# Ordering repairs in the raw-Bass graph-layer kernel: Pool constant setup, the projection loop's bank hand-off, and the spacer after register waits

A Trainium2 kernel in raw Bass, reviewed for correctness before it was run.

## The reference

~~~python
import numpy as np
import jax
import jax.numpy as jnp
def _softmax(x, axis=-1):
    return jax.nn.softmax(x, axis=axis)
def _gelu(x):
    return jax.nn.gelu(x, approximate=True)
def _silu(x):
    return jax.nn.silu(x)
def _sigmoid(x):
    return jax.nn.sigmoid(x)
def _layernorm(x, axis=-1, eps=1e-05):
    m = jnp.mean(x, axis=axis, keepdims=True)
    v = jnp.var(x, axis=axis, keepdims=True)
    return (x - m) / jnp.sqrt(v + eps)
def _scatter_add(tgt, idx, src, axis=0):
    return tgt.at[idx].add(src)
def _segment_sum(src, seg, n):
    return jax.ops.segment_sum(src, seg, n)
kernel_name = 'mk_adj_resnorm_d1_adj_r2_369131'
def setup_inputs(seed: int=0):
    np.random.seed(seed)
    _w = jnp.asarray
    def _rec_inputs():
        import jax
        import jax.numpy as jnp
        _gk = jax.random.key(seed)
        x = -9.806e-05 + 1 * jax.random.normal(jax.random.fold_in(_gk, 1), (8192, 128), jnp.float32)
        _a = jax.random.bernoulli(jax.random.fold_in(_gk, 2), 0.00195312, (8192, 8192))
        _a = jnp.logical_or(_a, jnp.swapaxes(_a, -1, -2))
        _a = jnp.logical_or(_a, jnp.eye(8192, dtype=bool))
        _af = _a.astype(jnp.float32)
        _af = _af * jax.random.uniform(jax.random.fold_in(_gk, 3), (8192, 8192), jnp.float32, 0.05, 1)
        adj = _af
        return (x, adj)
    x, adj = _rec_inputs()
    def _L0_gnn_setup():
        import jax, jax.numpy as jnp
        import numpy as np
        def _lap_mul(A, x):
            d = 1.0 / jnp.sqrt(jnp.sum(A, axis=-1))
            return d[:, None] * (A @ (d[:, None] * x))
        key = jax.random.key(seed)
        k1, k2, k3, k4, k5, k6 = jax.random.split(key, 6)
        N, D_IN, D_OUT = (2048, 128, 128)
        x = jax.random.normal(k1, (N, D_IN), dtype=jnp.float32)
        A = jax.random.uniform(k2, (N, N), dtype=jnp.float32)
        s1 = 1.0 / np.sqrt(D_IN)
        W1 = jax.random.uniform(k3, (D_IN, D_OUT), minval=-s1, maxval=s1, dtype=jnp.float32)
        b1 = jax.random.uniform(k4, (D_OUT,), minval=-s1, maxval=s1, dtype=jnp.float32)
        W2 = jax.random.uniform(k5, (D_IN, D_OUT), minval=-s1, maxval=s1, dtype=jnp.float32)
        b2 = jax.random.uniform(k6, (D_OUT,), minval=-s1, maxval=s1, dtype=jnp.float32)
        return {'x': x, 'A': A, 'W1': W1, 'b1': b1, 'W2': W2, 'b2': b2, 'sigma': 1, 'k': 4}
    _L0_gnn_all = _L0_gnn_setup()
    _L0_gnn_in = {k: v for k, v in _L0_gnn_all.items() if k in ('W1', 'b1', 'W2', 'b2')}
    del _L0_gnn_all
    return {'x': x, 'adj': adj, 'L0_gnn_W1': _L0_gnn_in['W1'], 'L0_gnn_b1': _L0_gnn_in['b1'], 'L0_gnn_W2': _L0_gnn_in['W2'], 'L0_gnn_b2': _L0_gnn_in['b2']}
def reference(x, adj, L0_gnn_W1, L0_gnn_b1, L0_gnn_W2, L0_gnn_b2):
    import jax
    import jax.numpy as jnp
    def _L0_gnn_ref(x, A, W1, b1, W2, b2, sigma, k):
        import jax, jax.numpy as jnp
        import numpy as np
        def _lap_mul(A, x):
            d = 1.0 / jnp.sqrt(jnp.sum(A, axis=-1))
            return d[:, None] * (A @ (d[:, None] * x))
        z = _lap_mul(A, x) @ W1 + b1
        z = jax.nn.leaky_relu(z, negative_slope=0.1)
        sq = jnp.sum(z * z, axis=-1)
        d2 = sq[:, None] + sq[None, :] - 2.0 * (z @ z.T)
        d2 = jnp.maximum(d2, 0.0)
        S = jnp.sqrt(d2 + 1e-10)
        S = jnp.exp(-S / (2.0 * sigma))
        order = jnp.argsort(-S, axis=-1)
        ranks = jnp.argsort(order, axis=-1)
        S = jnp.where(ranks < k, S, 0.0)
        A2 = S + A
        out = _lap_mul(A2, x) @ W2 + b2
        return out
    x = _layernorm(x + _L0_gnn_ref(x, adj, L0_gnn_W1, L0_gnn_b1, L0_gnn_W2, L0_gnn_b2, 1, 4), axis=-1)
    return x
_drawn_inputs = setup_inputs
def setup_inputs(seed=0):
    import zlib
    import numpy as np
    out = dict(_drawn_inputs(seed))
    spreads = {}
    factors = {}
    for name, (base, spread) in spreads.items():
        noise = np.random.default_rng([zlib.crc32(name.encode()), seed]).standard_normal(out[name].shape)
        drawn = base * np.exp(spread * noise) if base else spread * noise
        out[name] = jnp.asarray(drawn.astype(out[name].dtype))
    for name, factor in factors.items():
        out[name] = (out[name] * factor).astype(out[name].dtype)
    return out
~~~

## The kernel before

This version failed with a data race:

~~~text
RaceCondition: Serialization hazard (Pool instruction with Q7 core 4 writing SBUF partitions 64-79 then Pool instruction with Q7 core 0 writing SBUF partitions 64-79): the earlier instruction is Pool instruction #10 and engine Pool is only synchronized with Pool instructions through #8 when the current instruction issues; two Q7 cores both reading, or both writing, the same 16 SBUF partitions at the same time can corrupt data and hang the Pool engine (seen on trn2 hardware). Make the Pool engine wait for the earlier instruction's completion before it issues the current one.
Earlier instruction:
I-4826 :  PL TensorScalarAffineSelect out=[dt.float32@ident_set:[[128, 128], [1, 128]]] in=[R[Pool_val_1065353216_4827], dt.float32@ident_set:[[128, 128], [1, 128]]] base=0 pattern=[[-1, 128]] channel_multiplier=1 compare_op=AluOpType.not_equal fill_value=nan  update:S[neg_step]++1
Current instruction:
I-4830 :  PL Memset out=[dt.bfloat16@negsel_set+8192:[[128, 1], [1, 128]]] mode=Const constant=49024  update:S[neg_step]++1
~~~

~~~python
from contextlib import ExitStack
import concourse.bass as bass
from concourse import mybir
P = 128
N = 8192
D = 128
NB = N // P
SB = 1024
NS = N // SB
BS = SB // P
CH = 512
HB = BS // 2
RING = 3
TOPK = 4
EPS_D2 = 1e-10
EPS_LN = 1e-5
ALU = mybir.AluOpType
ACT = mybir.ActivationFunctionType
AX = mybir.AxisListType
F32 = mybir.dt.float32
BF16 = mybir.dt.bfloat16
U32 = mybir.dt.uint32
TILES_A = NS * NS
TILES_B = NS * (NS - 1) // 2
C0 = TILES_A + TILES_B
QB = NS * (NS + 1) // 2
QC = QB + TILES_B
def gnn_kernel(nc, at, xt, x, w1, b1, w2, b2, out, q_dram):
    with ExitStack() as ctx:
        def sb(name, shape, dt=F32):
            return ctx.enter_context(nc.sbuf_tensor(name, shape, dt))
        def sem(name):
            return ctx.enter_context(nc.semaphore(name))
        ring = sb("ring", [P, RING, BS, SB])
        Y = sb("Y", [P, NB, D])
        U = sb("U", [P, N])
        sqp = sb("sqp", [P, N], BF16)
        ystage = sb("ystage", [P, 2, HB, D])
        ptmp = sb("ptmp", [P, 2, CH])
        part = sb("part", [P, SB])
        rsum = sb("rsum", [P, SB])
        diag = sb("diag", [P, BS, P])
        ztmp = sb("ztmp", [P, CH])
        xts = sb("xts", [P, 2, CH])
        ident = sb("ident", [P, P])
        ones = sb("ones", [P, P])
        negsel = sb("negsel", [P, P], BF16)
        w2s = sb("w2s", [P, D])
        b1s = sb("b1s", [P, 1])
        b2b = sb("b2b", [P, 1, D])
        rn = sb("rn", [P, NB])
        dn = sb("dn", [P, NB])
        sqn = sb("sqn", [P, NB])
        d2n = sb("d2n", [P, NB])
        mhalf = sb("mhalf", [P, NB])
        top8 = sb("top8", [P, 2, 8])
        idx8 = sb("idx8", [P, 2, 8], U32)
        gidx = sb("gidx", [P, 2, TOPK], U32)
        stat = sb("stat", [P, 4, BS])
        w1s = diag[:, 0, :]
        b2r = diag[0:1, 1, :]
        zsq, resid = part, rsum
        rows = [ring[:, q, :, :].rearrange("p b i -> p (b i)") for q in range(2)]
        zst = rsum[:, 0:2 * P].rearrange("p (q i) -> p q i", q=2)
        topv = part[:, 0:NB * TOPK].rearrange("p (b k) -> p b k", k=TOPK)
        S = part[:, NB * TOPK:2 * NB * TOPK].rearrange("p (b k) -> p b k", k=TOPK)
        topi = part[:, 2 * NB * TOPK:3 * NB * TOPK].bitcast(U32).rearrange("p (b k) -> p b k", k=TOPK)
        acc, gsum, xin, obuf, osq, gath = (U[:, t * SB:(t + 1) * SB] for t in range(6))
        gsum, xin, obuf, osq = (v.rearrange("p (b d) -> p b d", b=BS) for v in (gsum, xin, obuf, osq))
        G = gath.rearrange("p (q k d) -> p q k d", q=2, k=TOPK)
        ps = ctx.enter_context(nc.psum_tensor("ps", [P, 8, CH], F32))
        PROD, BC, SQ, SMALL = 0, 2, 4, 6
        half_sem = [sem(f"half_sem{s}") for s in range(2 * RING)]
        half_loaded = sem("half_loaded")
        consts_in = sem("consts_in")
        const_step = sem("const_step")
        neg_step = sem("neg_step")
        xt_sem = [sem(f"xt_sem{q}") for q in range(2)]
        proj_done = sem("proj_done")
        proj_used = sem("proj_used")
        staged = [sem(f"staged{h}") for h in range(2)]
        w0_used = sem("w0_used")
        chunk_done = [sem(f"chunk_done{c}") for c in range(2)]
        evicted = [sem(f"evicted{c}") for c in range(2)]
        added = [sem(f"added{c}") for c in range(2)]
        part_done = sem("part_done")
        row_step = sem("row_step")
        rnat_done = sem("rnat_done")
        rn_copied = sem("rn_copied")
        d_ready = sem("d_ready")
        y_ready = sem("y_ready")
        u_done = sem("u_done")
        diag_ready = sem("diag_ready")
        bc_done = sem("bc_done")
        z_step = sem("z_step")
        zsq_ready = sem("zsq_ready")
        sq_done = sem("sq_done")
        sqn_copied = sem("sqn_copied")
        split_step = sem("split_step")
        z_staged = sem("z_staged")
        scores_done = sem("scores_done")
        banks_free = sem("banks_free")
        max_done = sem("max_done")
        row_free = sem("row_free")
        top_kept = sem("top_kept")
        dist_step = sem("dist_step")
        root_done = sem("root_done")
        s_ready = sem("s_ready")
        deg_step = sem("deg_step")
        d2_ready = sem("d2_ready")
        q_ready = sem("q_ready")
        q_stored = sem("q_stored")
        gidx_ready = sem("gidx_ready")
        g_sem = [sem(f"g_sem{q}") for q in range(2)]
        g_step = sem("g_step")
        turned = sem("turned")
        x_loaded = sem("x_loaded")
        ln_step = sem("ln_step")
        rstd_ready = sem("rstd_ready")
        out_stored = sem("out_stored")
        Z_OPS, SPLIT_OPS, LN_OPS = 6, 5, 11
        def products_before(n):
            if n >= TILES_A:
                return QB + n - TILES_A
            i, r = divmod(n, NS)
            return i * (i + 1) // 2 + max(0, r - (NS - 1 - i))
        def over(column, n):
            return column.rearrange("p (b a) -> p b a", a=1).to_broadcast([P, BS, n])
        def plain(engine):
            engine.wait_ge(const_step, 1)
        x_rows = x.rearrange("(i b p) d -> i p b d", b=BS, p=P)
        out_rows = out.rearrange("(i b p) d -> i p b d", b=BS, p=P)
        block = ctx.enter_context(nc.Block())
        @block.sync
        def _(sp):
            for dst, src in ((w1s, w1), (w2s[:, :], w2), (b1s[:, :], b1), (b2r, b2)):
                sp.dma_start(dst, src).then_inc(consts_in, 16)
            def pass_on(slot, h, turn):
                sp.wait_ge(half_sem[2 * slot + h], turn * 16 + 16)
                sp.sem_inc(half_loaded, 1)
            tiles = [(i, r) for i in range(NS) for r in range(NS)]
            tiles += [(NS - 1 - m, r) for m in range(1, NS) for r in range(m)]
            for n, (i, r) in enumerate(tiles):
                slot = n % RING
                if n >= RING:
                    sp.wait_ge(part_done, min(n - RING + 1, TILES_A))
                    if products_before(n - RING + 1):
                        sp.wait_ge(chunk_done[1], products_before(n - RING + 1))
                for h in range(2):
                    sp.dma_start(ring[:, slot, h * HB:(h + 1) * HB, :],
                                 at[i * NS + r, :, h * HB:(h + 1) * HB, :]).then_inc(half_sem[2 * slot + h], 16)
                    if n:
                        pass_on((n - 1) % RING, h, (n - 1) // RING)
            for h in range(2):
                pass_on((C0 - 1) % RING, h, (C0 - 1) // RING)
            def tile_c(c, t, g):
                slot, before = (C0 + t) % RING, (C0 + t - 1) % RING
                sp.wait_ge(chunk_done[1], c + (QC - RING + 1))
                for h in range(2):
                    sp.dma_start(ring[:, slot, h * HB:(h + 1) * HB, :],
                                 at[c, :, h * HB:(h + 1) * HB, :]).then_inc(half_sem[2 * slot + h], 16)
                    if not (isinstance(c, int) and c == 0):
                        pass_on(before, h, g + (C0 + t - 1) // RING)
            tile_c(0, 0, 0)
            sp.wait_ge(row_free, 2 + NB)
            tile_c(1, 1, 0)
            tile_c(2, 2, 0)
            with sp.Fori(1, NS * NS // RING) as g:
                for t in range(RING):
                    tile_c(g * RING + t, t, g)
            tile_c(NS * NS - 1, 0, NS * NS // RING)
            for h in range(2):
                pass_on((C0 + NS * NS - 1) % RING, h, (C0 + NS * NS - 1) // RING)
        @block.tensor
        def _(pe):
            def project(s0, w):
                with pe.Fori(0, NB // (2 * HB)) as g:
                    for q in range(2):
                        pe.wait_ge(xt_sem[q], g * 16 + (s0 // 2 * 16 + 16))
                        if s0 + q:
                            pe.wait_ge(proj_used, g * 2 + (s0 + q))
                        for b in range(HB):
                            mm = pe.matmul(ps[:, BC + q, b * D:(b + 1) * D], xts[:, q, b * P:(b + 1) * P],
                                           w, start=True, stop=True)
                        mm.then_inc(proj_done, 1)
            def product(q, n):
                for c in range(2):
                    if not (isinstance(q, int) and q == 0):
                        pe.wait_ge(evicted[c], q)
                    for b in range(BS):
                        if c == 0 and b % HB == 0:
                            pe.wait_ge(half_loaded, n * 2 + (1 + b // HB))
                            pe.wait_ge(staged[b // HB], q + 1)
                        mm = pe.matmul(ps[:, PROD + c, :], ystage[:, b // HB, b % HB, :],
                                       ring[:, n % RING, b, c * CH:(c + 1) * CH],
                                       start=(b == 0), stop=(b == BS - 1))
                        if c == 1 and b == HB - 1:
                            mm.then_inc(w0_used, 1)
                    mm.then_inc(chunk_done[c], 1)
            def spread_d(f):
                pe.wait_ge(diag_ready, f + 1)
                if f:
                    pe.wait_ge(z_step, Z_OPS * f)
                for c in range(2):
                    mm = pe.matmul(ps[:, BC + c, :], ones[:, :],
                                   diag[:, c * HB:(c + 1) * HB, :].rearrange("p b i -> p (b i)"),
                                   start=True, stop=True)
                mm.then_inc(bc_done, 1)
            def squares(f):
                pe.wait_ge(zsq_ready, f + 1)
                if f:
                    pe.wait_ge(split_step, SPLIT_OPS * f)
                    pe.wait_ge(sqn_copied, f)
                for c in range(2):
                    pe.matmul(ps[:, SQ + c, :], ones[:, :], zsq[:, c * CH:(c + 1) * CH], start=True, stop=True)
                for b in range(BS):
                    mm = pe.matmul(ps[:, SMALL, b:b + 1], zsq[:, b * P:(b + 1) * P], ones[:, 0:1],
                                   start=True, stop=True)
                mm.then_inc(sq_done, 1)
            pe.wait_ge(const_step, 2)
            pe.wait_ge(consts_in, 64)
            pe.matmul(ps[:, SMALL, 0:D], ones[0:1, :], b2r, start=True, stop=True).then_inc(proj_done, 1)
            project(0, w1s)
            pe.wait_ge(proj_used, 1)
            for i in range(NS):
                q0 = i * (i + 1) // 2
                if i:
                    with pe.Fori(0, i) as k:
                        product(k + q0, k + (NS * i + NS - 1 - i))
                pe.wait_ge(row_step, NS * (i + 1))
                if i:
                    pe.wait_ge(rn_copied, i)
                for b in range(BS):
                    mm = pe.matmul(ps[:, SMALL, b:b + 1], rsum[:, b * P:(b + 1) * P], ones[:, 0:1],
                                   start=True, stop=True)
                mm.then_inc(rnat_done, 1)
                product(q0 + i, NS * i + NS - 1)
            pe.wait_ge(proj_used, 1 + NB // HB)
            spread_d(0)
            pe.wait_ge(rn_copied, NS)
            for m in range(1, NS):
                q0 = QB + m * (m - 1) // 2
                with pe.Fori(0, m) as k:
                    product(k + q0, k + (q0 - QB + TILES_A))
                squares(m - 1)
                spread_d(m)
            pe.wait_ge(z_step, Z_OPS * NS - 1)
            project(NB // HB, w2s[:, :])
            squares(NS - 1)
            pe.wait_ge(split_step, SPLIT_OPS * NS)
            with pe.Fori(0, NB // 2) as g:
                for q in range(2):
                    pe.wait_ge(z_staged, g * 2 + (q + 1))
                    for cc in range(NS):
                        pair = 2 * (cc % 2)
                        pe.wait_ge(banks_free, g * (2 * NS) + (NS * q + cc + 1))
                        for c in range(2):
                            cols = slice((2 * cc + c) * CH, (2 * cc + c + 1) * CH)
                            pe.matmul(ps[:, pair + c, :], zst[:, q, :], U[:, cols], start=True, stop=False)
                            mm = pe.matmul(ps[:, pair + c, :], negsel[:, :], sqp[:, cols], start=False, stop=True)
                        mm.then_inc(scores_done, 1)
            pe.wait_ge(banks_free, 2 + NS * NB)
            with pe.Fori(0, NS) as i:
                with pe.Fori(0, NS) as r:
                    product(i * NS + r + QC, i * NS + r + C0)
                for c in range(2):
                    pe.wait_ge(added[c], i * NS + (QC + NS))
                pe.wait_ge(ln_step, i * LN_OPS)
                for b in range(BS):
                    mm = pe.transpose(ps[:, BC + b // HB, (b % HB) * P:(b % HB + 1) * P],
                                      acc[:, b * P:(b + 1) * P], ident[:, :])
                mm.then_inc(turned, 1)
        @block.scalar
        def _(act):
            def load_xt(s, q):
                act.dma_start(xts[:, q, :], xt[:, bass.ds(s * CH, CH)]).then_inc(xt_sem[q], 16)
            def keep_projection(s, q):
                act.wait_ge(proj_done, s + 2)
                act.activation(Y[:, bass.ds((s % (NB // HB)) * HB, HB), :].rearrange("p b d -> p (b d)"),
                               ps[:, BC + q, :], ACT.Copy).then_inc(proj_used, 1)
            def stage(q, j, h):
                if not (isinstance(q, int) and q == 0):
                    act.wait_ge(chunk_done[1] if h else w0_used, q)
                act.activation(ystage[:, h, :, :], Y[:, bass.ds(j * BS + h * HB, HB), :],
                               ACT.Copy).then_inc(staged[h], 1)
            def evict(q, c):
                act.wait_ge(chunk_done[c], q + 1)
                if not (isinstance(q, int) and q == 0):
                    act.wait_ge(added[c], q)
                act.activation(ptmp[:, c, :], ps[:, PROD + c, :], ACT.Copy).then_inc(evicted[c], 1)
            def step(q, j):
                for h in range(2):
                    evict(q - 1, h)
                    stage(q, j, h)
            def first(q, j):
                for h in range(2):
                    stage(q, j, h)
            def flush(q):
                for c in range(2):
                    evict(q, c)
            load_xt(0, 0)
            load_xt(1, 1)
            act.wait_ge(proj_done, 1)
            act.activation(b2b[:, 0, :], ps[:, SMALL, 0:D], ACT.Copy).then_inc(proj_used, 1)
            with act.Fori(0, NB // HB // 2) as g:
                for q in range(2):
                    keep_projection(g * 2 + q, q)
                    load_xt((g * 2 + (q + 2)) % (NB // HB), q)
            for i in range(NS):
                q0 = i * (i + 1) // 2
                if i:
                    first(q0, 0)
                if i > 1:
                    with act.Fori(1, i) as k:
                        step(k + q0, k)
                act.wait_ge(rnat_done, i + 1)
                act.activation(rn[:, i * BS:(i + 1) * BS], ps[:, SMALL, 0:BS], ACT.Copy).then_inc(rn_copied, 1)
                if i:
                    flush(q0 + i - 1)
                act.wait_ge(y_ready, i + 1)
                first(q0 + i, i)
                flush(q0 + i)
            def square(f):
                act.wait_ge(z_step, Z_OPS * (f + 1))
                if f:
                    act.wait_ge(sq_done, f)
                act.activation(zsq[:, :], U[:, (NS - 1 - f) * SB:(NS - f) * SB],
                               ACT.Square).then_inc(zsq_ready, 1)
            def keep_squares(f):
                act.wait_ge(sq_done, f + 1)
                act.activation(sqn[:, (NS - 1 - f) * BS:(NS - f) * BS], ps[:, SMALL, 0:BS],
                               ACT.Copy).then_inc(sqn_copied, 1)
            act.wait_ge(row_step, NS * NS)
            for m in range(1, NS):
                q0 = QB + m * (m - 1) // 2
                first(q0, NS - m)
                square(m - 1)
                if m > 1:
                    with act.Fori(1, m) as k:
                        step(k + q0, k + (NS - m))
                flush(q0 + m - 1)
                keep_squares(m - 1)
            for h in range(2):
                act.wait_ge(staged[h], QC)
            square(NS - 1)
            with act.Fori(0, NB // HB // 2 - 1) as g:
                for q in range(2):
                    keep_projection(g * 2 + (q + NB // HB), q)
                    load_xt(g * 2 + (q + 2), q)
            for q in range(2):
                keep_projection(2 * NB // HB - 2 + q, q)
            keep_squares(NS - 1)
            act.wait_ge(split_step, SPLIT_OPS * NS)
            act.sem_inc(banks_free, 2)
            with act.Fori(0, NB // 2) as g:
                for q in range(2):
                    act.wait_ge(row_free, g * 2 + (q + 1))
                    for cc in range(NS):
                        act.wait_ge(scores_done, g * (2 * NS) + (NS * q + cc + 1))
                        act.activation(rows[q][:, cc * SB:(cc + 1) * SB],
                                       ps[:, 2 * (cc % 2):2 * (cc % 2) + 2, :].rearrange("p c i -> p (c i)"),
                                       ACT.Copy).then_inc(banks_free, 1)
            act.wait_ge(dist_step, 2)
            act.activation(S, topv, ACT.Sqrt).then_inc(root_done, 1)
            act.wait_ge(root_done, 1)
            act.activation(S, S, ACT.Exp, scale=-0.5).then_inc(s_ready, 1)
            for j in range(NS):
                act.wait_ge(q_ready, j + 1)
                act.dma_start(q_dram[j * SB:(j + 1) * SB, :].rearrange("(b p) d -> p b d", p=P),
                              Y[:, j * BS:(j + 1) * BS, :]).then_inc(q_stored, 16)
            with act.Fori(0, NS) as i:
                first(i * NS + QC, (i + 1) % NS)
                with act.Fori(1, NS) as r:
                    step(i * NS + r + QC, (i + 1 + r) % NS)
                flush(i * NS + (QC + NS - 1))
            act.wait_ge(q_stored, 16 * NS)
        @block.vector
        def _(dve):
            with dve.Fori(0, NS) as i:
                for first in (True, False):
                    def sum_tile(n):
                        dve.wait_ge(half_loaded, n * 2 + 2)
                        dve.wait_ge(row_step, n)
                        dve.tensor_reduce(part[:, :], ring[:, n % RING, :, :].rearrange("p b i -> p i b"),
                                          AX.X, ALU.add).then_inc(part_done, 1)
                        dve.wait_ge(part_done, n + 1)
                    if first:
                        sum_tile(i * NS)
                        dve.wait_ge(rnat_done, i)
                        dve.tensor_copy(rsum[:, :], part[:, :]).then_inc(row_step, 1)
                    else:
                        with dve.Fori(1, NS) as r:
                            sum_tile(i * NS + r)
                            dve.tensor_tensor(rsum[:, :], rsum[:, :], part[:, :], ALU.add).then_inc(row_step, 1)
            dve.wait_ge(rnat_done, NS)
            with dve.Fori(0, NS) as f:
                sup = (f * (NS - 1) + (NS - 1)) % NS
                dve.wait_ge(bc_done, f + 1)
                dve.wait_ge(u_done, f + 1)
                for c in range(2):
                    u = U[:, bass.ds(sup * SB + c * CH, CH)]
                    dve.wait_ge(z_step, f * Z_OPS + 3 * c)
                    dve.tensor_tensor(ztmp[:, :], u, ps[:, BC + c, :], ALU.mult).then_inc(z_step, 1)
                    dve.wait_ge(z_step, f * Z_OPS + (3 * c + 1))
                    dve.tensor_scalar(ztmp[:, :], ztmp[:, :], b1s[:, :], None, ALU.add).then_inc(z_step, 1)
                    dve.wait_ge(z_step, f * Z_OPS + (3 * c + 2))
                    dve.scalar_tensor_tensor(out=u, in0=ztmp[:, :], scalar=0.1, in1=ztmp[:, :],
                                             op0=ALU.mult, op1=ALU.max).then_inc(z_step, 1)
                dve.wait_ge(sq_done, f + 1)
                sq = ps[:, SQ:SQ + 2, :].rearrange("p c i -> p (c i)")
                cols = bass.ds(sup * SB, SB)
                dve.tensor_copy(sqp[:, cols], sq).then_inc(split_step, 1)
                for t, p0 in enumerate((64, 96)):
                    dve.wait_ge(split_step, f * SPLIT_OPS + (2 * t + 1))
                    dve.tensor_tensor(resid[p0:P, :], sq[p0:P, :] if t == 0 else resid[p0:P, :],
                                      sqp[p0:P, cols], ALU.subtract).then_inc(split_step, 1)
                    dve.wait_ge(split_step, f * SPLIT_OPS + (2 * t + 2))
                    plain(dve)
                    dve.tensor_copy(sqp[p0:P, cols], resid[p0:P, :]).then_inc(split_step, 1)
            dve.wait_ge(sq_done, NS)
            dve.sem_inc(row_free, 2)
            with dve.Fori(0, NB // 2) as g:
                for q in range(2):
                    dve.wait_ge(banks_free, g * (2 * NS) + (NS * (q + 1) + 2))
                    dve.wait_ge(top_kept, g * 4 + 2 * q)
                    plain(dve)
                    dve.max(top8[:, q, :], rows[q]).then_inc(max_done, 1)
                    dve.wait_ge(max_done, g * 2 + (q + 1))
                    plain(dve)
                    dve.max_index(idx8[:, q, :], top8[:, q, :], rows[q]).then_inc(row_free, 1)
                    dve.tensor_copy(topv[:, bass.ds(g * 2 + q, 1), :], top8[:, q:q + 1, 0:TOPK]).then_inc(top_kept, 1)
                    dve.wait_ge(row_free, g * 2 + (q + 3))
                    dve.tensor_copy(topi[:, bass.ds(g * 2 + q, 1), :], idx8[:, q:q + 1, 0:TOPK]).then_inc(top_kept, 1)
            dve.wait_ge(top_kept, 2 * NB)
            dve.wait_ge(sqn_copied, NS)
            dve.tensor_tensor(topv, sqn.rearrange("p (b a) -> p b a", a=1).to_broadcast([P, NB, TOPK]), topv,
                              ALU.subtract).then_inc(dist_step, 1)
            dve.wait_ge(dist_step, 1)
            dve.tensor_scalar(topv, topv, 0.0, EPS_D2, ALU.max, ALU.add).then_inc(dist_step, 1)
            dve.wait_ge(s_ready, 1)
            dve.tensor_reduce(d2n[:, :], S, AX.X, ALU.add).then_inc(deg_step, 1)
            dve.wait_ge(deg_step, 1)
            dve.tensor_tensor(d2n[:, :], d2n[:, :], rn[:, :], ALU.add).then_inc(deg_step, 1)
            dve.wait_ge(d2_ready, 1)
            dve.wait_ge(proj_used, 1 + 2 * NB // HB)
            for j in range(NS):
                yj = Y[:, j * BS:(j + 1) * BS, :]
                dve.tensor_tensor(yj, yj, over(d2n[:, j * BS:(j + 1) * BS], D), ALU.mult).then_inc(q_ready, 1)
            dve.tensor_copy(gidx[:, 0, :], topi[:, 0, :]).then_inc(gidx_ready, 1)
            with dve.Fori(0, NS) as i:
                with dve.Fori(0, BS // 2) as rr:
                    for t in range(2):
                        blk = i * BS + rr * 2 + t
                        dve.wait_ge(g_step, blk * TOPK)
                        dve.tensor_copy(gidx[:, 1 - t:2 - t, :],
                                        topi[:, bass.ds((blk + 1) % NB, 1), :]).then_inc(gidx_ready, 1)
                        dve.wait_ge(g_sem[t], (i * (BS // 2) + rr + 1) * (16 * TOPK))
                        gs = gsum[:, bass.ds(rr * 2 + t, 1), :].rearrange("p a d -> p (a d)")
                        for k in range(TOPK):
                            sk = S[:, bass.ds(blk, 1), k:k + 1].rearrange("p a k -> p (a k)")
                            if k == 0:
                                dve.tensor_scalar(gs, G[:, t, k, :], sk, None, ALU.mult).then_inc(g_step, 1)
                            else:
                                dve.wait_ge(g_step, blk * TOPK + k)
                                dve.scalar_tensor_tensor(out=gs, in0=G[:, t, k, :], scalar=sk, in1=gs,
                                                         op0=ALU.mult, op1=ALU.add).then_inc(g_step, 1)
                steps = [0]
                def ln(instruction):
                    instruction.then_inc(ln_step, 1)
                    steps[0] += 1
                    dve.wait_ge(ln_step, i * LN_OPS + steps[0])
                d2i = d2n[:, bass.ds(i * BS, BS)]
                dve.wait_ge(turned, i + 1)
                dve.wait_ge(g_step, (i + 1) * (BS * TOPK))
                o = obuf.rearrange("p b d -> p (b d)")
                ln(dve.tensor_tensor(o, ps[:, BC:BC + 2, :].rearrange("p c i -> p (c i)"),
                                     gsum.rearrange("p b d -> p (b d)"), ALU.add))
                ln(dve.tensor_tensor(obuf, obuf, over(d2i, D), ALU.mult))
                dve.wait_ge(x_loaded, (i + 1) * 16)
                ln(dve.tensor_tensor(xin, xin, b2b[:, :, :].to_broadcast([P, BS, D]), ALU.add))
                ln(dve.tensor_tensor(obuf, obuf, xin, ALU.add))
                ln(dve.tensor_reduce(stat[:, 0, :], obuf, AX.X, ALU.add))
                ln(dve.tensor_scalar(stat[:, 1, :], stat[:, 0, :], 1.0 / D, None, ALU.mult))
                ln(dve.tensor_tensor(obuf, obuf, over(stat[:, 1, :], D), ALU.subtract))
                dve.wait_ge(out_stored, i * 16)
                ln(dve.tensor_tensor(osq, obuf, obuf, ALU.mult))
                ln(dve.tensor_reduce(stat[:, 2, :], osq, AX.X, ALU.add))
                ln(dve.tensor_scalar(stat[:, 3, :], stat[:, 2, :], 1.0 / D, EPS_LN, ALU.mult, ALU.add))
                dve.wait_ge(rstd_ready, i + 1)
                ln(dve.tensor_tensor(osq, obuf, over(stat[:, 3, :], D), ALU.mult))
        @block.gpsimd
        def _(pool):
            pool.memset(ident[:, :], 0.0).then_inc(const_step, 1)
            pool.memset(ones[:, :], 1.0).then_inc(const_step, 1)
            pool.memset(mhalf[:, :], -0.5).then_inc(const_step, 1)
            pool.memset(negsel[:, :], 0.0).then_inc(const_step, 1)
            pool.wait_ge(const_step, 4)
            pool.affine_select(out=ident[:, :], in_=ident[:, :], compare_op=ALU.not_equal, fill=1.0, base=0,
                               pattern=[[-1, P]], channel_multiplier=1).then_inc(neg_step, 1)
            for p0 in (0, 64, 96):
                pool.memset(negsel[p0:p0 + 1, :], -1.0).then_inc(neg_step, 1)
            pool.wait_ge(neg_step, 4)
            def add(q, row, fresh):
                for c in range(2):
                    u = U[:, row * SB + c * CH:row * SB + (c + 1) * CH]
                    pool.wait_ge(evicted[c], q + 1)
                    if fresh:
                        plain(pool)
                        pool.tensor_copy(u, ptmp[:, c, :]).then_inc(added[c], 1)
                    else:
                        pool.wait_ge(added[c], q)
                        pool.tensor_tensor(u, u, ptmp[:, c, :], ALU.add).then_inc(added[c], 1)
            def inverse_root(v, n):
                return pool.tensor_tensor(v, v, mhalf[:, 0:n], ALU.pow)
            def make_diag(f):
                if f:
                    pool.wait_ge(bc_done, f)
                j = NS - 1 - f
                pool.tensor_tensor(diag[:, :, :],
                                   ident[:, :].rearrange("p (a i) -> p a i", a=1).to_broadcast([P, BS, P]),
                                   over(dn[:, j * BS:(j + 1) * BS], P), ALU.mult).then_inc(diag_ready, 1)
            pool.wait_ge(proj_used, 1 + NB // HB)
            for i in range(NS):
                q0 = i * (i + 1) // 2
                if i > 1:
                    add(q0, i, True)
                if i > 2:
                    with pool.Fori(1, i - 1) as k:
                        add(k + q0, i, False)
                cols = slice(i * BS, (i + 1) * BS)
                pool.wait_ge(rn_copied, i + 1)
                pool.tensor_tensor(dn[:, cols], rn[:, cols], mhalf[:, 0:BS], ALU.pow).then_inc(d_ready, 1)
                pool.wait_ge(d_ready, i + 1)
                pool.tensor_tensor(Y[:, cols, :], Y[:, cols, :], over(dn[:, cols], D), ALU.mult).then_inc(y_ready, 1)
                if i:
                    add(q0 + i - 1, i, i == 1)
                add(q0 + i, i, i == 0)
            for c in range(2):
                pool.wait_ge(added[c], QB)
            pool.sem_inc(u_done, 1)
            make_diag(0)
            for m in range(1, NS):
                make_diag(m)
                q0 = QB + m * (m - 1) // 2
                with pool.Fori(0, m) as k:
                    add(k + q0, NS - 1 - m, False)
                for c in range(2):
                    pool.wait_ge(added[c], q0 + m)
                pool.sem_inc(u_done, 1)
            pool.wait_ge(split_step, SPLIT_OPS * NS)
            def double(b, q):
                zb = U[:, bass.ds(b * P, P)]
                pool.tensor_tensor(zst[:, q, :], zb, zb, ALU.add).then_inc(z_staged, 1)
            for q in range(2):
                double(q, q)
            with pool.Fori(0, NB // 2 - 1) as g:
                for q in range(2):
                    pool.wait_ge(scores_done, g * (2 * NS) + NS * (q + 1))
                    double(g * 2 + (q + 2), q)
            pool.wait_ge(deg_step, 2)
            inverse_root(d2n[:, :], NB).then_inc(d2_ready, 1)
            pool.wait_ge(q_stored, 16 * NS)
            def gather(i, r, t):
                pool.wait_ge(gidx_ready, i * BS + r + 1)
                plain(pool)
                for k in range(TOPK):
                    pool.indirect_dma_start(G[:, t, k, :], None, q_dram,
                                            bass.IndirectOffsetOnAxis(ap=gidx[:, t, k:k + 1], axis=0)
                                            ).then_inc(g_sem[t], 16)
            with pool.Fori(0, NS) as i:
                q0 = i * NS + QC
                pool.wait_ge(ln_step, i * LN_OPS)
                pool.dma_start(xin, x_rows[bass.ds(i, 1), :, :, :].rearrange("i p b d -> (i p) b d")
                               ).then_inc(x_loaded, 16)
                gather(i, 0, 0)
                pool.wait_ge(turned, i)
                add(q0, 0, True)
                gather(i, 1, 1)
                with pool.Fori(1, BS // 2) as rr:
                    for t in range(2):
                        add(q0 + rr * 2 + (t - 1), 0, False)
                        gather(i, rr * 2 + t, t)
                add(q0 + (NS - 1), 0, False)
                pool.wait_ge(ln_step, i * LN_OPS + (LN_OPS - 1))
                inverse_root(stat[:, 3, :], BS).then_inc(rstd_ready, 1)
                pool.wait_ge(ln_step, (i + 1) * LN_OPS)
                plain(pool)
                pool.dma_start(out_rows[bass.ds(i, 1), :, :, :].rearrange("i p b d -> (i p) b d"),
                               osq).then_inc(out_stored, 16)
            pool.wait_ge(out_stored, 16 * NS)
def kernel(x, adj, L0_gnn_W1, L0_gnn_b1, L0_gnn_W2, L0_gnn_b2):
    import numpy as np
    import concourse.bacc as bacc
    from concourse.bass_utils import run_bass_kernel_spmd
    a = np.asarray(adj).reshape(NS, SB, NS, BS, P).transpose(0, 2, 4, 3, 1)
    tiles = np.empty((NS * NS, P, BS, SB), a.dtype)
    for i in range(NS):
        for r in range(NS):
            tiles[i * NS + r] = a[i, (i + 1 + r) % NS]
    x = np.ascontiguousarray(x)
    arrays = {
        "at": tiles,
        "xt": np.ascontiguousarray(x.T),
        "x": x,
        "w1": np.ascontiguousarray(L0_gnn_W1),
        "b1": np.ascontiguousarray(L0_gnn_b1).reshape(D, 1),
        "w2": np.ascontiguousarray(L0_gnn_W2),
        "b2": np.ascontiguousarray(L0_gnn_b2).reshape(1, D),
    }
    nc = bacc.Bacc("TRN2", target_bir_lowering=False, num_devices=1)
    ins = [nc.dram_tensor(name, a.shape, F32, kind="ExternalInput").ap() for name, a in arrays.items()]
    out = nc.dram_tensor("out", [N, D], F32, kind="ExternalOutput").ap()
    q_dram = nc.dram_tensor("q_dram", [N, D], F32).ap()
    gnn_kernel(nc, *ins, out, q_dram)
    r = run_bass_kernel_spmd(nc, [arrays], core_ids=[0])
    return r.results[0]["out"]
~~~

## The change

The edit removes the reported hazard by making Pool wait for each constant-building instruction before it writes the next one-partition row of `negsel`. It makes every trip of the projection loop wait until ACT has emptied the PSUM bank that is about to be rewritten. The spacer `plain` becomes an increment of a new semaphore `passed`, so that a register-valued wait stays on its own instruction ahead of copies, max operations and DMAs.

~~~diff
--- before.py
+++ after.py
@@ -117,8 +117,9 @@
         x_loaded = sem("x_loaded")
         ln_step = sem("ln_step")
         rstd_ready = sem("rstd_ready")
         out_stored = sem("out_stored")
+        passed = sem("passed")
         Z_OPS, SPLIT_OPS, LN_OPS = 6, 5, 11
         def products_before(n):
             if n >= TILES_A:
                 return QB + n - TILES_A
@@ -126,9 +127,9 @@
             return i * (i + 1) // 2 + max(0, r - (NS - 1 - i))
         def over(column, n):
             return column.rearrange("p (b a) -> p b a", a=1).to_broadcast([P, BS, n])
         def plain(engine):
-            engine.wait_ge(const_step, 1)
+            engine.sem_inc(passed, 1)
         x_rows = x.rearrange("(i b p) d -> i p b d", b=BS, p=P)
         out_rows = out.rearrange("(i b p) d -> i p b d", b=BS, p=P)
         block = ctx.enter_context(nc.Block())
         @block.sync
@@ -176,10 +177,9 @@
             def project(s0, w):
                 with pe.Fori(0, NB // (2 * HB)) as g:
                     for q in range(2):
                         pe.wait_ge(xt_sem[q], g * 16 + (s0 // 2 * 16 + 16))
-                        if s0 + q:
-                            pe.wait_ge(proj_used, g * 2 + (s0 + q))
+                        pe.wait_ge(proj_used, g * 2 + (s0 + q))
                         for b in range(HB):
                             mm = pe.matmul(ps[:, BC + q, b * D:(b + 1) * D], xts[:, q, b * P:(b + 1) * P],
                                            w, start=True, stop=True)
                         mm.then_inc(proj_done, 1)
@@ -496,9 +496,10 @@
             pool.memset(negsel[:, :], 0.0).then_inc(const_step, 1)
             pool.wait_ge(const_step, 4)
             pool.affine_select(out=ident[:, :], in_=ident[:, :], compare_op=ALU.not_equal, fill=1.0, base=0,
                                pattern=[[-1, P]], channel_multiplier=1).then_inc(neg_step, 1)
-            for p0 in (0, 64, 96):
+            for t, p0 in enumerate((0, 64, 96)):
+                pool.wait_ge(neg_step, t + 1)
                 pool.memset(negsel[p0:p0 + 1, :], -1.0).then_inc(neg_step, 1)
             pool.wait_ge(neg_step, 4)
             def add(q, row, fresh):
                 for c in range(2):
~~~

## The check

The check is the build for the chip, then a run in the instruction-level simulator with its race detector on. The run must end, and the outputs must be finite and agree with the reference within bounds. The ways it can end:

A. it passes
B. a data race: two accesses to the same memory (SBUF, PSUM or DRAM) that nothing orders, a PSUM bank conflict among them
C. a semaphore race: a wait that different increments can meet, or an increment or clear that is not ordered with a wait and can change what the wait sees
D. deadlock or hang: instructions wait on each other for ever, whether the build finds the cycle, the simulator stops, or the run times out
E. NaN or inf turns up in an output or on the way
F. wrong values: finite, but they differ from the reference by more than the check allows
G. a read of memory that was never written or still holds another tile's data, or an access out of bounds
H. the build refuses the kernel: no space, an operand or instruction that the hardware rules do not allow, or a check of the builder such as low-precision accumulation
I. the chip stops the program with an error

## The review, before the run

**Pool constants.** The three `negsel` memsets now wait for `neg_step` 1, 2 and 3, and `pool.wait_ge(neg_step, 4)` follows. The affine_select makes the first increment. Each one-partition memset therefore starts only after every earlier Pool instruction has completed. The reported hazard is closed. Later Pool compute covers all 128 partitions, so each core stays on its own rows.

**`passed`.** DVE and Pool both increment it, nothing waits on it, and its total is a few hundred. The preceding wait still blocks the stream. SP already uses a register wait followed by `sem_inc` in `pass_on`, so the form builds.

**Projection.** Chunk s reuses the bank of chunk s-2, whose copy brings `proj_used` to s. The wait `g * 2 + (s0 + q)` equals s, for s0 = 0 and s0 = 16 alike. `xt_sem` reaches 16 × 9 before the second pass, which matches `s0 // 2 * 16 + 16` = 144.

**Ring.** Tile n waits for the sum and the products of tile n-3. In the last phase, `c + 62` means that product c+61, the slot's previous user, is done. Turns (92//3 = 30, 155//3 = 51) and slots agree. Slots 0 and 1 serve as `rows` and are refilled only after `row_free` reaches 66.

**Products and accumulation.** The chains `staged`, `w0_used`, `chunk_done`, `evicted` and `added` count 36, then 64, then 128, with one increment per product. Pool's adds before the degree wait are enough for ACT's `evict` to proceed, so no cycle appears.

**Distances and selection.** `Z_OPS` 6, `SPLIT_OPS` 5 and `LN_OPS` 11 match the instructions counted. The three bf16 parts at partitions 0, 64 and 96 keep about 24 bits of the squared norm. `top8`, `idx8`, `gidx` and `G` are each guarded by `top_kept`, `g_step` or `g_sem`.

**Layouts and numerics.** The host's tile rotation matches `(i + 1 + r) % NS`. Degree, leaky ReLU, self-neighbour and layer norm match the reference. SBUF comes to about 210,700 bytes per partition, which fits.

**The doubtful place: banks 2 and 3 at the start of scoring.** The second projection ends with `keep_projection(2 * NB // HB - 2 + q, q)`, which is chunks 30 and 31. ACT reads `ps[:, BC + q, :]` there, banks 2 and 3. ACT then issues `keep_squares(NS - 1)`, `act.wait_ge(split_step, SPLIT_OPS * NS)` and `act.sem_inc(banks_free, 2)`.

PE's second score chunk (cc = 1, pair = 2) overwrites those banks after waiting for `banks_free` ≥ 2. That value comes from the bare `sem_inc` alone.

What PE otherwise knows of ACT is less. The last projection chunk waited for `proj_used` ≥ 31, which is the copy of chunk 29. `squares(7)` waited for `zsq_ready` 8 and `sqn_copied` 7, both from before the copies of chunks 30 and 31. The `split_step` 40 chain runs through DVE, `sq_done` and PE, and says nothing about those copies. `proj_used` ≥ 33 is waited on only by DVE, much later. `sqn_copied` ≥ 8 is not waited on by PE.

The Trainium skill's "PSUM — Partial Sum Buffer" says a sequencer-only increment follows dispatch, not completion, of earlier engine work. On that reading nothing orders the two ACT reads before PE's writes. In time they are far apart, because five DVE operations intervene, so values would probably be right. A detector that works by ordering rather than time would report it. Banks 0 and 1 are safe, since `sqn_copied` 7 comes after the last eviction in ACT's order. The other `sem_inc` hand-offs (`u_done`, `half_loaded`, `row_free`) have their needed completions covered by waits.

This place deserves the least trust, and no line closes it. If the detector counts `sem_inc` as following ACT's earlier instructions, the kernel probably passes. A lesser doubt is the indirect DMAs issued behind an unawaited Pool add.

Chances: A 0.37, B 0.45, C 0.04, D 0.03, E 0.01, F 0.04, G 0.02, H 0.03, I 0.01.

Forecast: B

## The result

The version failed with a data race.

~~~text
PsumBankConflict: PSUM bank conflict (core 0): PE WRITE(ps) and the earlier Activation READ(ps) both use PSUM bank 2, partitions 0-31, and nothing orders them: the earlier instruction is Activation instruction #343 and engine PE is only synchronized with Activation instructions through #341. Two engines may not access one 2048-byte PSUM bank within the same 32-partition quadrant at the same time, reads included and whether or not their bytes overlap (here partitions 0-127 on Activation and 0-127 on PE): the bank is one single-ported RAM per partition and the hardware does not arbitrate. On trn2 the NEFF runs to completion and NRT reports TRAINIUM_NC_ERROR_TYPE_PSUM_COLLISION (NRT_EXEC_COMPLETED_WITH_ERR, code 1004), a colliding read can return corrupted data and a colliding Activation or DVE write is mostly dropped; measured for every pairing of a PE write, an Activation read or write and a DVE read or write in one block, clean across quadrants and across banks. Order the two with a semaphore wait, or put them on different banks. (neuron-cc's scheduler fences such pairs, in a pass concourse does not run; Tile serializes the accesses to each PSUM bank.)
Prior Instruction I-4164 : ACT Activation wait:S[proj_done]>=32 out=[dt.float32@Y_set+7168:[[8192, 128], [1, 512]]] in=[dt.float32@ps_set+1024:[[4096, 128], [1, 512]], 0, 1, 0] func=ActivationFunctionType.Copy  update:S[proj_used]++1
Current Instruction I-3084 :  PE Matmult wait:S[banks_free]>=R[PE_tmp_3081] out=[dt.float32@ps_set+1024:[[4096, 128], [1, 512]]] in=[dt.float32@U_set+1024:[[8192, 128], [1, 512]], dt.float32@rsum_set:[[1024, 128], [1, 128]]] start_tensor_calc=True stop_tensor_calc=False tile_size=(128, 128) tile_position=(0, 0) 
~~~

## The repair

A later version passed the same check. Against the failing version:

~~~diff
--- before.py
+++ after.py
@@ -351,6 +351,9 @@
                 keep_projection(2 * NB // HB - 2 + q, q)
             keep_squares(NS - 1)
             act.wait_ge(split_step, SPLIT_OPS * NS)
+            act.wait_ge(proj_used, 1 + 2 * NB // HB)
+            for c in range(2):
+                act.wait_ge(evicted[c], QC)
             act.sem_inc(banks_free, 2)
             with act.Fori(0, NB // 2) as g:
                 for q in range(2):
~~~

## Why

**The fault.** Near the end of its second projection, ACT empties two PSUM banks with `keep_projection(2 * NB // HB - 2 + q, q)`, that is, projection chunks 30 and 31. The copies read `ps[:, BC + q, :]`, which is banks 2 and 3. ACT then runs `keep_squares(NS - 1)`, waits with `act.wait_ge(split_step, SPLIT_OPS * NS)`, and declares four banks free with `act.sem_inc(banks_free, 2)`. That increment is a separate sequencer instruction. Nothing in front of it waits for the two copies to complete.

**The two instructions in the message.** The earlier one waits for `proj_done` ≥ 32. `keep_projection` waits for `s + 2`, so s = 30 and the bank is 2. Its output offset agrees: (30 % 16) × 4 × 128 = 7168.

The PE instruction writes `ps_set+1024`, also bank 2, from `U_set+1024` and the first half of `zst`. In code that is q = 0, cc = 1, c = 0. It belongs to the first trip of g, because on a later trip `banks_free` must come from ACT's score copies, which are issued after instruction #343. For g = 0 the wait is `banks_free` ≥ 2, and the bare `sem_inc` alone satisfies it.

**What PE had seen of ACT.** The last projection chunk, s0 + 2g + q = 16 + 14 + 1, waited for `proj_used` ≥ 31. One increment comes from `b2b` and thirty from chunks 0 to 29. Counting ACT's activations and DMA starts from one, waits left out, up to the copy of chunk 29:

- 64 products × 4 copies = 256
- `b2b` and 16 first-pass copies = 17
- `rn` copies = 8, `square` = 8, `keep_squares` = 7
- 14 second-pass copies
- 18 first-pass DMAs and 13 second-pass DMAs

The sum is 341. The DMA for the last `xt` slice is then #342 and the copy of chunk 30 is #343, which matches "only synchronized with Activation instructions through #341". PE's later waits, `zsq_ready` 8, `sqn_copied` 7, `split_step` 40 and `z_staged` 1, reach no later ACT instruction.

**What the change had to do with it.** These lines are the same in the version before. Its run stopped earlier, at the Pool hazard. That the conflict would have followed there is not run. The projection edit leaves the wait for s0 = 16 as it was, and neither `passed` nor the Pool waits touch these banks.

**The repair.** `act.wait_ge(proj_used, 1 + 2 * NB // HB)` waits for 33, so both copies have completed before ACT raises `banks_free`. This is a real ordering, because the copies themselves make those increments on completion. It covers bank 3 too, whose copy would be #344 and was equally unordered, though no run reported it.

The loop over `evicted[c]` up to `QC` = 64 concerns banks 0 and 1. The last evictions precede chunk 29's copy in ACT's order, so the detector's bound of #341 already covered them. Those two waits look like added safety, but a version with only the `proj_used` line is not run.

## On a chip

The hazard is real in kind: the Trainium skill's "PSUM — Partial Sum Buffer" says that two engines in one bank and quadrant at once raise `PSUM_COLLISION` (status 1004), that a colliding read mostly gets wrong data, and that a sequencer-only increment does not signal completion. In this code the five DVE split operations run between PE's last squares and the increment, so an actual overlap is unlikely, but no wait excludes it, and nothing shown measures it.

## The review in hindsight

The review named the fault and its letter. The deciding step was to ask where the value 2 comes from: "That value comes from the bare `sem_inc` alone." It then listed the main waits by which PE could have learned of ACT's progress (not `z_staged`, which adds nothing later) and found that the best reached "the copy of chunk 29". The message says the same, with #341 against #343.

It also placed the conflict correctly: cc = 1, pair 2, banks 2 and 3, of which the message names bank 2. Its closing of banks 0 and 1 agrees with the detector's bound. It separated time from order, noting that values would probably be right while an order-based detector would still report. The lesser doubt about indirect DMAs is answered, as far as this check goes, by the later version, which passed without touching them.

## What to carry to other kernels

When a bank or buffer is handed to another engine by a standalone `sem_inc`, list the engine instructions still using it and find, for each, a wait that cannot be met before it completes, either ahead of the increment or on the receiving engine, or, for the issuing engine's own instructions, an explicit drain ahead of the increment. Program order on the issuing engine does not supply that, and neither does a wait on a third engine's work when that work did not itself wait for those completions. After fixing a first reported race, check the phase boundaries that the stopped run may never have reached, especially where PSUM banks change their role.
